# A change to a kernel

A Trainium2 kernel in raw Bass. Each change is traced through the code before it is run; then its result is given, and at the end why.

## The inputs

From the reference program:

~~~python
kernel_name = 'mk_seq_postln_d2_jaxref_r8_ebc5c9'
~~~

The reference program's inputs, by name, type and shape:

~~~text
L0_attn_x: float32 [16, 256, 128]
L0_attn_W_in: float32 [256, 128]
L0_attn_b_in: float32 [256]
L0_attn_conv_w: float32 [256, 1, 4]
L0_attn_conv_b: float32 [256]
L0_attn_W_x: float32 [64, 256]
L0_attn_b_x: float32 [64]
L0_attn_W_dt: float32 [64, 256]
L0_attn_b_dt: float32 [64]
L0_attn_A_log: float32 [64]
L0_attn_D_mat: float32 [64, 256]
L0_attn_W_out: float32 [128, 256]
L0_attn_b_out: float32 [128]
L0_ffn_router_gate: float32 [8, 128]
L0_ffn_w_gate: float32 [8, 512, 128]
L0_ffn_router_up: float32 [8, 128]
L0_ffn_w_up: float32 [8, 512, 128]
L0_ffn_router_down: float32 [8, 512]
L0_ffn_w_down: float32 [8, 128, 512]
L1_attn_ln_gamma: float32 [128]
L1_attn_ln_beta: float32 [128]
L1_attn_W_in: float32 [512, 128]
L1_attn_conv_w: float32 [256, 1, 4]
L1_attn_conv_b: float32 [256]
L1_attn_W_out: float32 [128, 256]
L1_attn_A: float32 [16, 16]
L1_attn_Bm: float32 [16, 256]
L1_attn_Cm: float32 [16, 256]
L1_ffn_Wqkv: float32 [6, 128, 3072]
L1_ffn_q_scale: float32 [6, 64]
L1_ffn_k_scale: float32 [6, 64]
L1_ffn_Wo: float32 [6, 1024, 128]
L1_ffn_ln_g: float32 [6, 128]
L1_ffn_ln_b: float32 [6, 128]
L1_ffn_W1: float32 [6, 128, 682]
L1_ffn_b1: float32 [6, 682]
L1_ffn_W2: float32 [6, 341, 128]
L1_ffn_b2: float32 [6, 128]
~~~

## The kernel

This version passes the check below. Parts that the changes do not touch are left out, as marked.

~~~python
from contextlib import ExitStack
import numpy as np
import concourse.bass as bass
from concourse import mybir
F32 = mybir.dt.float32
BF16 = mybir.dt.bfloat16
I32 = mybir.dt.int32
U32 = mybir.dt.uint32
ALU = mybir.AluOpType
ACT = mybir.ActivationFunctionType
AX = mybir.AxisListType
NSEQ, L, D, P = 16, 256, 128, 128
T = L // P
# ... lines 14 to 17 left out
NE, FI = 8, 512
CF = FI // P
DEPTH, HEADS, HD, WIN = 6, 16, 64, 32
NW = L // WIN
NG = 4
# ... lines 23 to 25 left out
EPS = 1e-5
ROUNDS = 3
RS = 1 + 4 * ROUNDS
VRS = 3 + 3 * ROUNDS
MAGIC = float(0x5F3759DF)
class Steps:
    def __init__(self, ctx, nc, name, steps):
        self.sem = ctx.enter_context(nc.semaphore(name))
        self.index, k = {}, 0
        for s in steps.split():
            s, _, m = s.partition("*")
            k += int(m or 1)
            self.index[s] = k
        self.per = k
    def passed(self, n):
        return n * self.per
    def at(self, step, n, back=0):
        return n * self.per + (self.index[step] - back)
def later(n):
    return not isinstance(n, int) or n > 0
def each_sequence(eng, body):
    body(0)
    with eng.Fori(1, NSEQ) as s:
        body(s)
def at_rest(eng):
    eng.nop(nofuse=True)
def newton_rsqrt(eng, st, n, step, y, var, h, t):
    def own(k):
        count = st.at(step, n, RS - k)
        if not isinstance(count, int) or count > 0:
            eng.wait_ge(st.sem, count)
            at_rest(eng)
    own(0)
    eng.tensor_scalar(h, var, -0.5, 0.0, ALU.mult, ALU.add).then_inc(st.sem, 1)
    for r in range(ROUNDS):
        if r:
            own(1 + 4 * r)
        eng.tensor_tensor(t, y, y, ALU.mult).then_inc(st.sem, 1)
        own(2 + 4 * r)
        eng.tensor_tensor(t, t, h, ALU.mult).then_inc(st.sem, 1)
        own(3 + 4 * r)
        eng.tensor_scalar(t, t, 1.0, 1.5, ALU.mult, ALU.add).then_inc(st.sem, 1)
        own(4 + 4 * r)
        eng.tensor_tensor(y, y, t, ALU.mult).then_inc(st.sem, 1)
def vector_rsqrt(v, st, n, step, y, var, h, t):
    def own(k):
        v.wait_ge(st.sem, st.at(step, n, VRS - k))
    own(0)
    v.tensor_scalar(y.bitcast(I32), var.bitcast(I32), 1, None, ALU.logical_shift_right).then_inc(st.sem, 1)
    v.tensor_scalar(h, var, -0.5, None, ALU.mult).then_inc(st.sem, 1)
    own(1)
    v.tensor_scalar(y.bitcast(I32), y.bitcast(I32), -1.0, MAGIC, ALU.mult, ALU.add).then_inc(st.sem, 1)
    for r in range(ROUNDS):
        own(3 + 3 * r)
        v.tensor_tensor(t, y, y, ALU.mult).then_inc(st.sem, 1)
        own(4 + 3 * r)
        v.tensor_tensor(t, t, h, ALU.mult).then_inc(st.sem, 1)
        own(5 + 3 * r)
        v.scalar_tensor_tensor(y, t, 1.5, y, ALU.add, ALU.mult).then_inc(st.sem, 1)
def layernorm_stats(v, st, n, src, stats, mv, step_in):
    for t in range(T):
        v.bn_stats(stats[:, t, :], src(t)).then_inc(st.sem, 1)
    v.wait_ge(st.sem, st.at(step_in + "bn", n))
    at_rest(v)
    for t in range(T):
        v.bn_aggr(mv[:, t, :], stats[:, t, :]).then_inc(st.sem, 1)
def rsqrt_seed(v, st, n, pre, var, bits):
    v.tensor_scalar(bits, var, 1, None, ALU.logical_shift_right).then_inc(st.sem, 1)
    v.wait_ge(st.sem, st.at(pre + "sh", n))
    v.tensor_scalar(bits, bits, -1.0, MAGIC, ALU.mult, ALU.add).then_inc(st.sem, 1)
def program(nc, I, out):
    top = ExitStack()
    with top:
        X = top.enter_context(nc.sbuf_tensor("X", [P, NSEQ, T, D], F32))
        ident = top.enter_context(nc.sbuf_tensor("ident", [P, P], F32))
# ... lines 101 to 104 left out
def tools(nc):
    ctx = ExitStack()
    def sb(name, shape, dt=F32):
        return ctx.enter_context(nc.sbuf_tensor(name, shape, dt))
    def ps(name, shape, dt=F32):
        return ctx.enter_context(nc.psum_tensor(name, shape, dt))
    return ctx, sb, ps
def ssm_phase(nc, I, X, ident):
    ctx, sb, ps = tools(nc)
    with ctx:
# ... lines 115 to 131 left out
        xst = sb("a_xst", [P, 2, L])
# ... lines 133 to 141 left out
        stats = sb("a_stats", [P, T, 6])
        mv = sb("a_mv", [P, T, 2])
        ve = sb("a_ve", [P, T])
        y = sb("a_y", [P, T])
        h = sb("a_h", [P, T])
        tt = sb("a_t", [P, T])
# ... lines 148 to 150 left out
        pu = ps("a_pu", [S0, 512])
        pz = ps("a_pz", [P, 512])
        loaded = ctx.enter_context(nc.semaphore("a_loaded"))
# ... lines 154 to 159 left out
        va = Steps(ctx, nc, "a_va", "pre rel wx om dbx scan res bn*2 ag*2 ve sh sd out*2")
        aa = Steps(ctx, nc, "a_aa", "xpad abs exp ln dA")
        ga = Steps(ctx, nc, "a_ga", f"stage rs*{RS}")
        LOADS = 11
        block = ctx.enter_context(nc.Block())
        @block.sync
        def _(e):
            for dst, src in [(ident[:, :], I["ident"]), (win[:, :, :], I["a_win"]), (wxd[:, :, :], I["a_wxd"]),
                             (cw[:, :, :], I["a_cw"]), (bias_in[:, :, :], I["a_bias_in"]), (svec[:, :], I["a_svec"]),
                             (dmt[:, :, :], I["a_dmt"]), (wot[:, :, :], I["a_wot"]), (bout[:, :], I["a_bout"]),
                             (ind[:, :], I["ind"]), (ones[:, :], I["ones"])]:
                e.dma_start(dst, src).then_inc(loaded, 16)
            e.dma_start(X[:, :, :, :], I["x"]).then_inc(xl, 16)
        @block.gpsimd
        def _(e):
            e.memset(xpad[:, :, 0:TAPS - 1], 0.0).then_inc(gset, 1)
            e.wait_ge(xl, 16)
            def sequence(s):
                if later(s):
                    e.wait_ge(pe.sem, pe.passed(s))
                at_rest(e)
                e.tensor_copy(xst[:, 0, :], X[:, s, :, :].rearrange("p t d -> p (t d)")).then_inc(ga.sem, 1)
                e.wait_ge(va.sem, va.at("sd", s))
                at_rest(e)
                newton_rsqrt(e, ga, s, "rs", y[:, :], ve[:, :], h[:, :], tt[:, :])
            each_sequence(e, sequence)
        @block.vector
        def _(e):
            e.wait_ge(loaded, 16 * LOADS)
            for c in range(CI):
                for k in range(TAPS):
                    e.tensor_scalar(scaled[:, c, k, :], wxd[:, c, :], cw[:, c, k:k + 1], None, ALU.mult).then_inc(vset, 1)
                e.tensor_scalar(bsc[:, c, 0:TAPS], cw[:, c, :], bias_in[:, c, 0:1], None, ALU.mult).then_inc(vset, 1)
# ... lines 193 to 197 left out
            e.tensor_copy(wzo[:, :], pf[0:S0, 0:D]).then_inc(vset, 1)
            e.wait_ge(aset, 1)
            e.tensor_scalar(aneg[:, 0:1], ealog[:, :], -1.0, None, ALU.mult).then_inc(vset, 1)
            e.wait_ge(vset, CI * (TAPS + 2) + 4)
            e.reciprocal(aneg[:, 1:2], aneg[:, 0:1]).then_inc(vset, 1)
            e.wait_ge(vset, CI * (TAPS + 2) + 5)
            def sequence(s):
                e.wait_ge(pe.sem, pe.at("u", s))
                if later(s):
                    e.wait_ge(aa.sem, aa.passed(s))
                e.tensor_scalar(pre[:, 0, :], pu[:, 0:L], svec[:, 0:1], None, ALU.add).then_inc(va.sem, 1)
                e.wait_ge(aa.sem, aa.at("ln", s))
                e.scalar_tensor_tensor(dt_[:, :], pre[:, 0, :], 0.0, pre[:, 3, :], ALU.max, ALU.add).then_inc(va.sem, 1)
                e.tensor_scalar(wx[:, :], pu[:, L:2 * L], svec[:, 1:2], aneg[:, 1:2], ALU.add, ALU.mult).then_inc(va.sem, 1)
                e.wait_ge(aa.sem, aa.at("dA", s))
                e.tensor_scalar(om[:, :], dA[:, :], -1.0, 1.0, ALU.mult, ALU.add).then_inc(va.sem, 1)
                e.wait_ge(va.sem, va.at("om", s))
                e.tensor_tensor(dbx[:, :], om[:, :], wx[:, :], ALU.mult).then_inc(va.sem, 1)
                e.wait_ge(va.sem, va.at("dbx", s))
                e.tensor_tensor_scan(z[:, 0, :], dA[:, :], dbx[:, :], 0.0, ALU.mult, ALU.add).then_inc(va.sem, 1)
                e.wait_ge(pe.sem, pe.at("y", s))
                e.tensor_tensor(res[:, :, :], X[:, s, :, :], pz[:, 0:L].rearrange("p (t d) -> p t d", t=T), ALU.add)\
                    .then_inc(va.sem, 1)
                e.wait_ge(va.sem, va.at("res", s))
                layernorm_stats(e, va, s, lambda t: res[:, t, :], stats, mv, "")
                e.wait_ge(va.sem, va.at("ag", s))
                e.tensor_scalar(ve[:, :], mv[:, :, 1], EPS, None, ALU.add).then_inc(va.sem, 1)
                e.wait_ge(va.sem, va.at("ve", s))
                rsqrt_seed(e, va, s, "", ve[:, :].bitcast(I32), y[:, :].bitcast(I32))
                e.wait_ge(ga.sem, ga.at("rs", s))
                for t in range(T):
                    e.tensor_scalar(X[:, s, t, :], res[:, t, :], mv[:, t, 0:1], y[:, t:t + 1], ALU.subtract, ALU.mult)\
                        .then_inc(va.sem, 1)
            each_sequence(e, sequence)
        @block.scalar
        def _(e):
            e.wait_ge(loaded, 16 * LOADS)
            e.activation(ealog[:, :], svec[:, 2:3], ACT.Exp).then_inc(aset, 1)
            e.wait_ge(gset, 1)
            e.wait_ge(vset, CI * (TAPS + 2) + 5)
            def sequence(s):
                e.wait_ge(pe.sem, pe.at("xt", s))
                e.activation(xpad[:, 0, TAPS - 1:], px[:, 0:L], ACT.Copy).then_inc(aa.sem, 1)
                e.wait_ge(va.sem, va.at("pre", s))
                e.activation(pre[:, 1, :], pre[:, 0, :], ACT.Abs).then_inc(aa.sem, 1)
                e.wait_ge(aa.sem, aa.at("abs", s))
                e.activation(pre[:, 2, :], pre[:, 1, :], ACT.Exp, scale=-1.0).then_inc(aa.sem, 1)
                e.wait_ge(aa.sem, aa.at("exp", s))
                e.activation(pre[:, 3, :], pre[:, 2, :], ACT.Ln, bias=1.0).then_inc(aa.sem, 1)
                e.wait_ge(va.sem, va.at("rel", s))
                e.activation(dA[:, :], dt_[:, :], ACT.Exp, scale=aneg[:, 0:1]).then_inc(aa.sem, 1)
            each_sequence(e, sequence)
        @block.tensor
        def _(e):
            e.wait_ge(loaded, 16 * LOADS)
            e.wait_ge(vset, CI * (TAPS + 2))
            for k in range(TAPS):
                for c in range(CI):
                    e.matmul(pf[:, k * P:(k + 1) * P], win[:, c, :], scaled[:, c, k, :], start=c == 0, stop=c == CI - 1)
            for c in range(CI):
                m = e.matmul(pb[:, 0:2 * S0], bsc[:, c, :], wxd[:, c, :], start=c == 0, stop=c == CI - 1)
            m.then_inc(pset, 1)
            e.wait_ge(vset, CI * (TAPS + 2) + 2)
            for c in range(CI):
                m = e.matmul(pf[0:S0, 0:D], dmt[:, c, :], wot[:, c, :], start=c == 0, stop=c == CI - 1)
            m.then_inc(pset, 1)
            e.wait_ge(vset, CI * (TAPS + 2) + 3)
            def sequence(s):
                e.wait_ge(ga.sem, ga.at("stage", s))
                if later(s):
                    e.wait_ge(aa.sem, aa.passed(s))
                for t in range(T):
                    m = e.transpose(px[:, t * P:(t + 1) * P], xst[:, 0, t * P:(t + 1) * P], ident[:, :])
                m.then_inc(pe.sem, 1)
                e.wait_ge(aa.sem, aa.at("xpad", s))
                for a in range(2):
                    o = pu[:, a * L:(a + 1) * L]
                    for k in range(TAPS):
                        e.matmul(o, fused[:, k, a * S0:(a + 1) * S0], xpad[:, 0, k:k + L], start=k == 0, stop=False)
                    m = e.matmul(o, beta[:, a * S0:(a + 1) * S0], ind[:, :], start=False, stop=True)
                m.then_inc(pe.sem, 1)
                e.wait_ge(va.sem, va.at("scan", s))
                for t in range(T):
                    o = pz[:, t * P:(t + 1) * P]
                    e.matmul(o, z[:, 0, t * P:(t + 1) * P], wzo[:, :], start=True, stop=False)
                    m = e.matmul(o, ones[:, :], bout[:, :], start=False, stop=True)
                m.then_inc(pe.sem, 1)
            each_sequence(e, sequence)
def moe_phase(nc, I, X, ident):
    ctx, sb, ps = tools(nc)
    with ctx:
        wg = sb("b_wg", [P, NE, FI])
        wu = sb("b_wu", [P, NE, FI])
        wd = sb("b_wd", [P, CF, NE * D])
# ... lines 292 to 298 stand in the diff
        ix = sb("b_ix", [P, 3 * T, 8], U32)
        ixf = sb("b_ixf", [P, 3 * T, 8])
        df = sb("b_df", [P, 3 * T])
        ex = sb("b_ex", [P, 3 * T])
        sm = sb("b_sm", [P, 3 * T])
        pr = sb("b_pr", [P, 2, 3 * T])
        oh = sb("b_oh", [P, 3 * T, NE])
# ... lines 306 to 313 stand in the diff
        mv = sb("b_mv", [P, T, 2])
        ve = sb("b_ve", [P, T])
# ... lines 316 to 334 stand in the diff
                             (wg[:, :, :], I["b_wg"]), (wu[:, :, :], I["b_wu"]), (wd[:, :, :], I["b_wd"])]:
# ... lines 336 to 476 stand in the diff
    with ctx:
        winT = sb("c_winT", [P, 2 * DI])
        winu = sb("c_winu", [P, CI, D])
        cwb = sb("c_cwb", [P, TAPS, DI])
        cvb = sb("c_cvb", [P, CI])
        gb = sb("c_gb", [P, 2])
        wot = sb("c_wot", [P, CI, D])
        am = sb("c_am", [S1, NK, 2, S1])
        bmT = sb("c_bmT", [P, CI, S1])
        cm = sb("c_cm", [S1, DI])
        wc = sb("c_wc", [P, TAPS, DI])
        bw = sb("c_bw", [P, S1])
        xh = sb("c_xh", [P, T, D])
        xn = sb("c_xn", [P, TAPS - 1 + L])
        sg = sb("c_sg", [P, CI, L])
        sz = sb("c_sz", [P, CI, L])
        st = [sb("c_st0", [S1, L]), sb("c_st1", [S1, L])]
        yT = sb("c_yT", [P, CI, L])
        res = sb("c_res", [P, T, D])
        stats = sb("c_stats", [P, T, 6])
        mv = sb("c_mv", [P, 2, T, 2])
        ve = sb("c_ve", [P, 2, T])
        y = sb("c_y", [P, 2, T])
        h = sb("c_h", [P, T])
        tt = sb("c_t", [P, T])
        px = ps("c_px", [P, 512])
        pc = ps("c_pc", [P, CI, L])
        pz = ps("c_pz", [P, CI, L])
        pst = [ps("c_ps0", [S1, 512]), ps("c_ps1", [S1, 512])]
        pk = ps("c_pk", [P, CI, L])
        po = ps("c_po", [P, 512])
        loaded = ctx.enter_context(nc.semaphore("c_loaded"))
        vset = ctx.enter_context(nc.semaphore("c_vset"))
        pset = ctx.enter_context(nc.semaphore("c_pset"))
        gset = ctx.enter_context(nc.semaphore("c_gset"))
        pe = Steps(ctx, nc, "c_pe", f"xt v conv z dbl*{NK} k y")
        va = Steps(ctx, nc, "c_va", f"Ibn*2 Iag*2 Ive Ish Isd xh*2 v0 hd*{NK} ad*{NK} kc ky res bn*2 ag*2 ve sh sd out*2"
                   .replace(f"hd*{NK} ad*{NK}", " ".join(f"hd{k} ad{k}" for k in range(NK))))
        aa = Steps(ctx, nc, "c_aa", "xn sg*2 sz")
        ga = Steps(ctx, nc, "c_ga", f"Irs*{RS} rs*{RS}")
        LOADS = 9
        block = ctx.enter_context(nc.Block())
        @block.sync
        def _(e):
            for dst, src in [(winT[:, :], I["c_winT"]), (winu[:, :, :], I["c_winu"]),
                             (cwb[:, :, :], I["c_cw"].to_broadcast([P, TAPS, DI])),
                             (cvb[:, :], I["c_cvb"]), (gb[:, :], I["c_gb"]), (wot[:, :, :], I["c_wot"]),
                             (am[:, 0, :, :], I["c_am"]), (bmT[:, :, :], I["c_bmT"]), (cm[:, :], I["c_cm"])]:
                e.dma_start(dst, src).then_inc(loaded, 16)
        @block.gpsimd
        def _(e):
            e.memset(xn[:, 0:TAPS - 1], 0.0).then_inc(gset, 1)
            def sequence(s):
                e.wait_ge(va.sem, va.at("Isd", s))
                at_rest(e)
                newton_rsqrt(e, ga, s, "Irs", y[:, 0, :], ve[:, 0, :], h[:, :], tt[:, :])
                e.wait_ge(va.sem, va.at("sd", s))
                e.wait_ge(ga.sem, ga.at("Irs", s))
                at_rest(e)
                newton_rsqrt(e, ga, s, "rs", y[:, 1, :], ve[:, 1, :], h[:, :], tt[:, :])
            each_sequence(e, sequence)
        @block.vector
        def _(e):
            e.wait_ge(loaded, 16 * LOADS)
            for k in range(TAPS):
                e.tensor_tensor(wc[:, k, :], winT[:, 0:DI], cwb[:, k, :], ALU.mult).then_inc(vset, 1)
# ... lines 543 to 548 left out
            def sequence(s):
                layernorm_stats(e, va, s, lambda t: X[:, s, t, :], stats, mv[:, 0, :, :], "I")
                e.wait_ge(va.sem, va.at("Iag", s))
                e.tensor_scalar(ve[:, 0, :], mv[:, 0, :, 1], EPS, None, ALU.add).then_inc(va.sem, 1)
                e.wait_ge(va.sem, va.at("Ive", s))
                rsqrt_seed(e, va, s, "I", ve[:, 0, :].bitcast(I32), y[:, 0, :].bitcast(I32))
                e.wait_ge(ga.sem, ga.at("Irs", s))
                for t in range(T):
                    e.tensor_scalar(xh[:, t, :], X[:, s, t, :], mv[:, 0, t, 0:1], y[:, 0, t:t + 1], ALU.subtract, ALU.mult)\
                        .then_inc(va.sem, 1)
                e.wait_ge(pe.sem, pe.at("v", s))
                e.tensor_copy(st[0][:, :], po[0:S1, 0:L]).then_inc(va.sem, 1)
                for k in range(NK):
                    a, b, d = st[k % 2], st[(k + 1) % 2], 1 << k
# ... lines 563 to 565 left out
                    e.tensor_tensor(b[:, d:L], pst[k % 2][:, 0:L - d], a[:, d:L], ALU.add).then_inc(va.sem, 1)
                e.wait_ge(aa.sem, aa.at("sg", s))
                e.wait_ge(pe.sem, pe.at("k", s))
                e.tensor_tensor(yT[:, :, :], pk[:, :, :], sg[:, :, :], ALU.add).then_inc(va.sem, 1)
                e.wait_ge(va.sem, va.at("kc", s))
                e.wait_ge(aa.sem, aa.at("sz", s))
                e.tensor_tensor(yT[:, :, :], yT[:, :, :], sz[:, :, :], ALU.mult).then_inc(va.sem, 1)
                e.wait_ge(pe.sem, pe.at("y", s))
                e.scalar_tensor_tensor(res[:, :, :], X[:, s, :, :], 2.0, po[:, 0:L].rearrange("p (t d) -> p t d", t=T),
                                       ALU.mult, ALU.add).then_inc(va.sem, 1)
                e.wait_ge(va.sem, va.at("res", s))
                layernorm_stats(e, va, s, lambda t: res[:, t, :], stats, mv[:, 1, :, :], "")
                e.wait_ge(va.sem, va.at("ag", s))
                e.tensor_scalar(ve[:, 1, :], mv[:, 1, :, 1], EPS, None, ALU.add).then_inc(va.sem, 1)
                e.wait_ge(va.sem, va.at("ve", s))
                rsqrt_seed(e, va, s, "", ve[:, 1, :].bitcast(I32), y[:, 1, :].bitcast(I32))
                e.wait_ge(ga.sem, ga.at("rs", s))
                for t in range(T):
                    e.tensor_scalar(X[:, s, t, :], res[:, t, :], mv[:, 1, t, 0:1], y[:, 1, t:t + 1], ALU.subtract, ALU.mult)\
# ... lines 585 to 587 left out
        def _(e):
            e.wait_ge(loaded, 16 * LOADS)
            e.wait_ge(gset, 1)
            def sequence(s):
                e.wait_ge(pe.sem, pe.at("xt", s))
                e.activation(xn[:, TAPS - 1:], px[:, 0:L], ACT.Identity, bias=gb[:, 1:2], scale=gb[:, 0:1]).then_inc(aa.sem, 1)
                e.wait_ge(pe.sem, pe.at("conv", s))
                for c in range(CI):
                    e.activation(sg[:, c, :], pc[:, c, :], ACT.Silu, bias=cvb[:, c:c + 1]).then_inc(aa.sem, 1)
                e.wait_ge(pe.sem, pe.at("z", s))
                e.activation(sz[:, :, :], pz[:, :, :], ACT.Sigmoid).then_inc(aa.sem, 1)
            each_sequence(e, sequence)
        @block.tensor
        def _(e):
            e.wait_ge(loaded, 16 * LOADS)
# ... lines 603 to 611 left out
            def sequence(s):
# ... lines 613 to 616 left out
                e.wait_ge(aa.sem, aa.at("xn", s))
# ... lines 618 to 640 left out
def transformer_phase(nc, I, X, ident, out):
    ctx, sb, ps = tools(nc)
    ORDER = [1, 3, 5, 7, 0, 2, 4, 6]
    N = HEADS * HD
    with ctx:
# ... lines 646 to 671 left out
        V = [sb(f"V{i}", [P, T, 2, N]) for i in range(2)]
        mx = sb("mx", [P, NG, NW])
        sm = sb("sm", [P, NG, NW])
# ... lines 675 to 680 left out
        stats = sb("stats", [P, T, 6])
        mv = sb("mv", [P, T, 2])
        ve = sb("ve", [P, T])
# ... lines 684 to 700 left out
        sem = {k: ctx.enter_context(nc.semaphore(k)) for k in
               ("const_loaded", "wqkv_loaded", "wo_loaded", "mlp_loaded", "rows_loaded", "v_setup", "g_setup",
                "tables", "v_shifted", "end_v", "stored")}
# ... lines 704 to 708 left out
        va = Steps(ctx, nc, "dve_a", f"rd0 rd1 mn0 nw0*{VRS} qn0 qn1 cs0 sn0*2 cs1 sn1*2 rd2 rd3 mn1 nw1*{VRS} "
                   "qn2 cs2 sn2*2 qn3 cs3 sn3*2")
        ga = Steps(ctx, nc, "pool_a", "st ad0 ad1 ad2 ad3")
# ... lines 712 to 718 left out
        block = ctx.enter_context(nc.Block())
        layer0 = {}
        def passes(run, eng):
# ... lines 722 to 742 left out
            last = DEPTH * NSEQ
# ... lines 744 to 746 left out
        def _(e):
            for dst, src in [(tab[:, :, :, :], I["tab"]), (mask[:, :], I["mask"]), (ones[:, :], I["ones"])]:
                e.dma_start(dst, src).then_inc(sem["const_loaded"], 16)
# ... lines 750 to 760 left out
            def run(A, B, C):
# ... lines 762 to 785 left out
            e.wait_ge(sem["end_v"], 4 + 3 * NSEQ * T)
            e.dma_start(out, X[:, :, :, :]).then_inc(sem["stored"], 16)
            e.wait_ge(sem["stored"], 16)
        @block.gpsimd
        def _(e):
# ... lines 791 to 795 left out
            def run(A, B, C):
                if A:
                    n, s, par, l = A
                    if not layer0["now"]:
                        e.wait_ge(vc.sem, vc.at("add", n - NSEQ))
                    if later(n):
                        e.wait_ge(pa.sem, pa.at("xt", n - 1))
# ... lines 803 to 808 left out
                        e.wait_ge(pc.sem, pc.at("xt", n - 1))
                    at_rest(e)
                    e.tensor_copy(yin[:, :], X[:, s, :, :].rearrange("p t d -> p (t d)")).then_inc(gc.sem, 1)
                def add(u):
# ... lines 813 to 819 left out
                    e.wait_ge(vc.sem, vc.at("sd", C[0]))
# ... lines 821 to 831 left out
        def _(e):
# ... lines 833 to 839 left out
            def run(A, B, C):
# ... lines 841 to 913 left out
                        e.wait_ge(vc.sem, vc.at("ag", c))
                        e.tensor_scalar(ve[:, :], mv[:, :, 1], EPS, None, ALU.add).then_inc(vc.sem, 1)
                        e.wait_ge(vc.sem, vc.at("ve", c))
# ... lines 917 to 919 left out
                        e.wait_ge(gc.sem, gc.at("rs", C[0]))
# ... lines 921 to 961 left out
            e.wait_ge(vc.sem, vc.at("add", DEPTH * NSEQ - 1))
            e.tensor_tensor(X0[:, :, :, :], X0[:, :, :, :], X[:, :, :, :], ALU.add).then_inc(ev, 1)
            e.wait_ge(ev, 1)
            xf = X0[:, :, :, :].rearrange("p s t d -> p (s t) d")
# ... lines 966 to 981 left out
        def _(e):
            e.wait_ge(sem["g_setup"], 6)
            def run(A, B, C):
                def copy_m(kind, u):
                    if A:
                        n, s, par, l = A
                        for i, half in enumerate("ab"):
# ... lines 989 to 992 left out
                            if kind == "v":
                                dst, src = V[par][:, u, 0, i * 512:(i + 1) * 512], pM[i][:, :]
                            else:
# ... lines 996 to 998 left out
                                src = pM[i][:, :].rearrange("p (c t) -> p c t", c=4)
# ... lines 1000 to 1031 left out
                    e.wait_ge(pa.sem, pa.at("xt", A[0]))
# ... lines 1033 to 1038 left out
                    e.wait_ge(pc.sem, pc.at("xt", C[0]))
# ... lines 1040 to 1070 left out
        def _(e):
# ... lines 1072 to 1079 left out
            def run(A, B, C):
# ... lines 1081 to 1091 left out
                    e.wait_ge(ga.sem, ga.at("st", n))
# ... lines 1093 to 1190 left out
                    e.wait_ge(gc.sem, gc.at("st", c))
                    if later(c):
                        e.wait_ge(vc.sem, vc.at("add", c - 1))
# ... lines 1194 to 1200 left out
                    e.wait_ge(sc.sem, sc.at("sh", c))
# ... lines 1202 to 1266 left out
def layout(i):
# ... lines 1268 to 1314 left out
    a["iota"] = np.tile(np.arange(NE, dtype=f), (P, 1))
# ... lines 1316 to 1338 left out
    I = {k: nc.dram_tensor("in_" + k, v.shape, mybir.dt.from_np(v.dtype), kind="ExternalInput").ap() for k, v in arrays.items()}
# ... lines 1340 to 1343 left out
~~~

## The check

Each version is built for the chip and then run in the instruction-level simulator with its race detector on. The run must end, and the outputs must be finite and agree with the reference within bounds. A version can fail by a data race, a semaphore race, a deadlock, NaN or inf, wrong values, a read of memory that it has not written, or a refusal by the build. The simulator fills memory that was never written with NaN and refuses most reads of bytes that still belong to an earlier tile.

## Change 1, to the kernel above

~~~diff
--- before.py
+++ after.py
@@ -292,7 +292,7 @@
         rgu = sb("b_rgu", [P, 2 * NE])
         rd = sb("b_rd", [P, CF, NE])
         iota = sb("b_iota", [P, NE])
-        xst = sb("b_xst", [P, L])
+        xst = [sb(f"b_xst{i}", [P, L]) for i in range(2)]
         xT = sb("b_xT", [P, L])
         lg = sb("b_lg", [P, 3 * T, NE])
         mx = sb("b_mx", [P, 3 * T, 8])
@@ -306,8 +306,8 @@
         o2 = sb("b_o2", [P, 3 * T, NE])
         cb = sb("b_cb", [P, 3 * T, NE])
         xc = sb("b_xc", [P, T, 2 * NE, D])
-        xcT = sb("b_xcT", [P, 2 * NE, L])
-        sig = sb("b_sig", [P, CF, L])
+        xcT = [sb(f"b_xcT{i}", [P, 2 * NE, L]) for i in range(2)]
+        sig = sb("b_sig", [P, CF * L])
         it = sb("b_it", [P, CF, L])
         acc = sb("b_acc", [P, T, D])
         stats = sb("b_stats", [P, T, 6])
@@ -316,19 +316,30 @@
         y = sb("b_y", [P, T])
         h = sb("b_h", [P, T])
         tt = sb("b_t", [P, T])
-        pg = ps("b_pg", [P, CF, L])
-        pu = ps("b_pu", [P, CF, L])
-        pd = ps("b_pd", [P, NE, D])
+        pg = ps("b_pg", [P, CF * L])
+        pu = ps("b_pu", [P, CF * L])
+        pd = ps("b_pd", [P, NE * D])
         pm = [ps("b_pm0", [P, 512]), ps("b_pm1", [P, 512])]
+        pdown = [pg, pd]
         loaded = ctx.enter_context(nc.semaphore("b_loaded"))
-        pe = Steps(ctx, nc, "b_pe", "xt lg ct*16 g u ld d*2")
-        route = "mx{0}*{1} ix{0}*{1} xf{0} df{0} sm{0} p0{0} p1{0} oh{0}*{1} o2{0}*{1} cb{0}"
-        va = Steps(ctx, nc, "b_va", "lc " + route.format("g", 2 * T) + f" xc*{T * 2 * NE} gu ldc "
-                   + route.format("d", T) + f" acc*{T * NE} bn*2 ag*2 ve sh sd out*2")
-        aa = Steps(ctx, nc, "b_aa", "xT exg ctc*16 sig exd")
-        ga = Steps(ctx, nc, "b_ga", f"stage rs*{RS}")
+        route = "mx*{0} ix*{0} xf df sm p0 p1 oh*{0} o2*{0} cb"
+        pr_ = Steps(ctx, nc, "b_pe_r", f"xt lg ct*{2 * NE}")
+        vr = Steps(ctx, nc, "b_dve_r", "lc " + route.format(2 * T) + f" xc*{T * 2 * NE}")
+        ar = Steps(ctx, nc, "b_act_r", f"xT ex ctc*{2 * NE}")
+        gr = Steps(ctx, nc, "b_pool_r", "st")
+        pm_ = Steps(ctx, nc, "b_pe_m", "g*2 u ld d0 d1")
+        vm = Steps(ctx, nc, "b_dve_m", "gu lc " + route.format(T) + f" acc0*{NE} acc1*{NE} bn*2 ag*2 ve nw*{VRS} out*2")
+        am_ = Steps(ctx, nc, "b_act_m", "sig*2 ex")
         LOADS = 6
         block = ctx.enter_context(nc.Block())
+        def passes(run, eng):
+            run((0, 0), None)
+            run((1, 1), (0, 0))
+            with eng.Fori(0, (NSEQ - 2) // 2) as i:
+                for p in range(2):
+                    n = 2 * i + (2 + p)
+                    run((n, p), (n - 1, 1 - p))
+            run(None, (NSEQ - 1, 1))
         @block.sync
         def _(e):
             for dst, src in [(rgu[:, :], I["b_rgu"]), (iota[:, :], I["iota"]), (rd[:, :, :], I["b_rd"]),
@@ -336,141 +347,195 @@
                 e.dma_start(dst, src).then_inc(loaded, 16)
         @block.gpsimd
         def _(e):
-            def sequence(s):
-                if later(s):
-                    e.wait_ge(pe.sem, pe.passed(s))
-                if later(s):
-                    e.wait_ge(va.sem, va.passed(s))
+            def run(R, M):
+                if R:
+                    n, p = R
+                    if not isinstance(n, int) or n >= 2:
+                        e.wait_ge(vm.sem, vm.at("acc1", n - 2))
+                        at_rest(e)
+                    e.tensor_copy(xst[p][:, :], X[:, n, :, :].rearrange("p t d -> p (t d)")).then_inc(gr.sem, 1)
+            passes(run, e)
+        @block.vector
+        def _(e):
+            e.wait_ge(loaded, 16 * LOADS)
+            def top2(st, act, n, a, b):
+                e.wait_ge(st.sem, st.at("lc", n))
                 at_rest(e)
-                e.tensor_copy(xst[:, :], X[:, s, :, :].rearrange("p t d -> p (t d)")).then_inc(ga.sem, 1)
-                e.wait_ge(va.sem, va.at("sd", s))
+                for j in range(a, b):
+                    e.max(mx[:, j, :], lg[:, j, :]).then_inc(st.sem, 1)
+                e.wait_ge(st.sem, st.at("mx", n))
                 at_rest(e)
-                newton_rsqrt(e, ga, s, "rs", y[:, :], ve[:, :], h[:, :], tt[:, :])
-            each_sequence(e, sequence)
-        def top2(e, s, q, a, b):
-            at_rest(e)
-            for j in range(a, b):
-                e.max(mx[:, j, :], lg[:, j, :]).then_inc(va.sem, 1)
-            e.wait_ge(va.sem, va.at("mx" + q, s))
-            at_rest(e)
-            for j in range(a, b):
-                e.max_index(ix[:, j, :], mx[:, j, :], lg[:, j, :]).then_inc(va.sem, 1)
-            e.wait_ge(va.sem, va.at("ix" + q, s))
-            e.tensor_copy(ixf[:, a:b, :], ix[:, a:b, :]).then_inc(va.sem, 1)
-            e.tensor_tensor(df[:, a:b], mx[:, a:b, 1], mx[:, a:b, 0], ALU.subtract).then_inc(va.sem, 1)
-            e.wait_ge(aa.sem, aa.at("ex" + q, s))
-            e.tensor_scalar(sm[:, a:b], ex[:, a:b], 1.0, None, ALU.add).then_inc(va.sem, 1)
-            e.wait_ge(va.sem, va.at("sm" + q, s))
-            e.reciprocal(pr[:, 0, a:b], sm[:, a:b]).then_inc(va.sem, 1)
-            e.wait_ge(va.sem, va.at("p0" + q, s))
-            e.tensor_tensor(pr[:, 1, a:b], pr[:, 0, a:b], ex[:, a:b], ALU.mult).then_inc(va.sem, 1)
-            e.wait_ge(va.sem, va.at("p1" + q, s))
-            for j in range(a, b):
-                e.tensor_scalar(oh[:, j, :], iota[:, :], ixf[:, j, 0:1], pr[:, 0, j:j + 1], ALU.is_equal, ALU.mult)\
-                    .then_inc(va.sem, 1)
-            for j in range(a, b):
-                e.tensor_scalar(o2[:, j, :], iota[:, :], ixf[:, j, 1:2], pr[:, 1, j:j + 1], ALU.is_equal, ALU.mult)\
-                    .then_inc(va.sem, 1)
-            e.wait_ge(va.sem, va.at("o2" + q, s))
-            e.tensor_tensor(cb[:, a:b, :], oh[:, a:b, :], o2[:, a:b, :], ALU.add).then_inc(va.sem, 1)
-            e.wait_ge(va.sem, va.at("cb" + q, s))
-        @block.vector
+                for j in range(a, b):
+                    e.max_index(ix[:, j, :], mx[:, j, :], lg[:, j, :]).then_inc(st.sem, 1)
+                e.wait_ge(st.sem, st.at("ix", n))
+                e.tensor_copy(ixf[:, a:b, :], ix[:, a:b, :]).then_inc(st.sem, 1)
+                e.tensor_tensor(df[:, a:b], mx[:, a:b, 1], mx[:, a:b, 0], ALU.subtract).then_inc(st.sem, 1)
+                e.wait_ge(act.sem, act.at("ex", n))
+                e.tensor_scalar(sm[:, a:b], ex[:, a:b], 1.0, None, ALU.add).then_inc(st.sem, 1)
+                e.wait_ge(st.sem, st.at("sm", n))
+                e.reciprocal(pr[:, 0, a:b], sm[:, a:b]).then_inc(st.sem, 1)
+                e.wait_ge(st.sem, st.at("p0", n))
+                e.tensor_tensor(pr[:, 1, a:b], pr[:, 0, a:b], ex[:, a:b], ALU.mult).then_inc(st.sem, 1)
+                e.wait_ge(st.sem, st.at("p1", n))
+                for j in range(a, b):
+                    e.tensor_scalar(oh[:, j, :], iota[:, :], ixf[:, j, 0:1], pr[:, 0, j:j + 1], ALU.is_equal, ALU.mult)\
+                        .then_inc(st.sem, 1)
+                for j in range(a, b):
+                    e.tensor_scalar(o2[:, j, :], iota[:, :], ixf[:, j, 1:2], pr[:, 1, j:j + 1], ALU.is_equal, ALU.mult)\
+                        .then_inc(st.sem, 1)
+                e.wait_ge(st.sem, st.at("o2", n))
+                e.tensor_tensor(cb[:, a:b, :], oh[:, a:b, :], o2[:, a:b, :], ALU.add).then_inc(st.sem, 1)
+                e.wait_ge(st.sem, st.at("cb", n))
+            def run(R, M):
+                if R:
+                    n, p = R
+                    e.wait_ge(pr_.sem, pr_.at("lg", n))
+                    e.tensor_copy(lg[:, 0:2 * T, :], pm[1][:, 0:2 * T * NE].rearrange("p (j n) -> p j n", n=NE))\
+                        .then_inc(vr.sem, 1)
+                    top2(vr, ar, n, 0, 2 * T)
+                    for x in range(2 * NE):
+                        for t in range(T):
+                            j = 2 * t + x // NE
+                            e.tensor_scalar(xc[:, t, x, :], xst[p][:, t * D:(t + 1) * D], cb[:, j, x % NE:x % NE + 1],
+                                            None, ALU.mult).then_inc(vr.sem, 1)
+                if M:
+                    m, p = M
+                    e.wait_ge(am_.sem, am_.at("sig", m))
+                    e.wait_ge(pm_.sem, pm_.at("u", m))
+                    e.tensor_tensor(it[:, :, :].rearrange("p c l -> p (c l)"), pu[:, :], sig[:, :], ALU.mult).then_inc(vm.sem, 1)
+                    e.wait_ge(pm_.sem, pm_.at("ld", m))
+                    e.tensor_copy(lg[:, 2 * T:3 * T, :], pm[1][:, 0:T * NE].rearrange("p (j n) -> p j n", n=NE))\
+                        .then_inc(vm.sem, 1)
+                    top2(vm, am_, m, 2 * T, 3 * T)
+                    for t in range(T):
+                        e.wait_ge(pm_.sem, pm_.at(f"d{t}", m))
+                        for x in range(NE):
+                            if x:
+                                e.wait_ge(vm.sem, vm.at(f"acc{t}", m, NE - x))
+                            e.scalar_tensor_tensor(acc[:, t, :], pdown[t][:, x * D:(x + 1) * D], cb[:, 2 * T + t, x:x + 1],
+                                                   acc[:, t, :] if x else xst[p][:, t * D:(t + 1) * D],
+                                                   ALU.mult, ALU.add).then_inc(vm.sem, 1)
+                    e.wait_ge(vm.sem, vm.at("acc1", m))
+                    layernorm_stats(e, vm, m, lambda t: acc[:, t, :], stats, mv, "")
+                    e.wait_ge(vm.sem, vm.at("ag", m))
+                    e.tensor_scalar(ve[:, :], mv[:, :, 1], EPS, None, ALU.add).then_inc(vm.sem, 1)
+                    vector_rsqrt(e, vm, m, "nw", y[:, :], ve[:, :], h[:, :], tt[:, :])
+                    e.wait_ge(vm.sem, vm.at("nw", m))
+                    for t in range(T):
+                        e.tensor_scalar(X[:, m, t, :], acc[:, t, :], mv[:, t, 0:1], y[:, t:t + 1], ALU.subtract, ALU.mult)\
+                            .then_inc(vm.sem, 1)
+            passes(run, e)
+        @block.scalar
+        def _(e):
+            def run(R, M):
+                if R:
+                    n, p = R
+                    e.wait_ge(pr_.sem, pr_.at("xt", n))
+                    e.activation(xT[:, :], pm[0][:, 0:L], ACT.Copy).then_inc(ar.sem, 1)
+                    e.wait_ge(vr.sem, vr.at("df", n))
+                    e.activation(ex[:, 0:2 * T], df[:, 0:2 * T], ACT.Exp).then_inc(ar.sem, 1)
+                if M:
+                    m, q = M
+                    for j in range(2):
+                        e.wait_ge(pm_.sem, pm_.at("g", m, 1 - j))
+                        if j == 0 and later(m):
+                            e.wait_ge(vm.sem, vm.at("gu", m - 1))
+                        e.activation(sig[:, j * 512:(j + 1) * 512], pg[:, j * 512:(j + 1) * 512], ACT.Silu).then_inc(am_.sem, 1)
+                if R:
+                    for x in range(2 * NE):
+                        e.wait_ge(pr_.sem, pr_.at("ct", n, 2 * NE - 1 - x))
+                        e.activation(xcT[p][:, x, :], pm[x % 2][:, 0:L], ACT.Copy).then_inc(ar.sem, 1)
+                if M:
+                    e.wait_ge(vm.sem, vm.at("df", m))
+                    e.activation(ex[:, 2 * T:3 * T], df[:, 2 * T:3 * T], ACT.Exp).then_inc(am_.sem, 1)
+            passes(run, e)
+        @block.tensor
         def _(e):
             e.wait_ge(loaded, 16 * LOADS)
-            def sequence(s):
-                e.wait_ge(pe.sem, pe.at("lg", s))
-                e.tensor_copy(lg[:, 0:2 * T, :], pm[1][:, 0:2 * T * NE].rearrange("p (j n) -> p j n", n=NE)).then_inc(va.sem, 1)
-                e.wait_ge(va.sem, va.at("lc", s))
-                top2(e, s, "g", 0, 2 * T)
-                for t in range(T):
-                    for r in range(2):
-                        for n in range(NE):
-                            if t == 0 and r == 0 and n == 0:
-                                if later(s):
-                                    e.wait_ge(pe.sem, pe.passed(s))
-                            j = 2 * t + r
-                            e.tensor_scalar(xc[:, t, r * NE + n, :], xst[:, t * D:(t + 1) * D], cb[:, j, n:n + 1],
-                                            None, ALU.mult).then_inc(va.sem, 1)
-                e.wait_ge(aa.sem, aa.at("sig", s))
-                e.wait_ge(pe.sem, pe.at("u", s))
-                e.tensor_tensor(it[:, :, :], pu[:, :, :], sig[:, :, :], ALU.mult).then_inc(va.sem, 1)
-                e.wait_ge(pe.sem, pe.at("ld", s))
-                e.tensor_copy(lg[:, 2 * T:3 * T, :], pm[1][:, 0:T * NE].rearrange("p (j n) -> p j n", n=NE)).then_inc(va.sem, 1)
-                e.wait_ge(va.sem, va.at("ldc", s))
-                top2(e, s, "d", 2 * T, 3 * T)
-                for t in range(T):
-                    e.wait_ge(pe.sem, pe.at("d", s, T - 1 - t))
-                    for n in range(NE):
-                        src = xst[:, t * D:(t + 1) * D] if n == 0 else acc[:, t, :]
-                        if n:
-                            e.wait_ge(va.sem, va.at("acc", s, T * NE - t * NE - n))
-                        e.scalar_tensor_tensor(acc[:, t, :], pd[:, n, :], cb[:, 2 * T + t, n:n + 1], src,
-                                               ALU.mult, ALU.add).then_inc(va.sem, 1)
-                e.wait_ge(va.sem, va.at("acc", s))
-                layernorm_stats(e, va, s, lambda t: acc[:, t, :], stats, mv, "")
-                e.wait_ge(va.sem, va.at("ag", s))
-                e.tensor_scalar(ve[:, :], mv[:, :, 1], EPS, None, ALU.add).then_inc(va.sem, 1)
-                e.wait_ge(va.sem, va.at("ve", s))
-                rsqrt_seed(e, va, s, "", ve[:, :].bitcast(I32), y[:, :].bitcast(I32))
-                e.wait_ge(ga.sem, ga.at("rs", s))
-                for t in range(T):
-                    e.tensor_scalar(X[:, s, t, :], acc[:, t, :], mv[:, t, 0:1], y[:, t:t + 1], ALU.subtract, ALU.mult)\
-                        .then_inc(va.sem, 1)
-            each_sequence(e, sequence)
-        @block.scalar
-        def _(e):
-            def sequence(s):
-                e.wait_ge(pe.sem, pe.at("xt", s))
-                e.activation(xT[:, :], pm[0][:, 0:L], ACT.Copy).then_inc(aa.sem, 1)
-                e.wait_ge(va.sem, va.at("dfg", s))
-                e.activation(ex[:, 0:2 * T], df[:, 0:2 * T], ACT.Exp).then_inc(aa.sem, 1)
-                for n in range(2 * NE):
-                    e.wait_ge(pe.sem, pe.at("ct", s, 2 * NE - 1 - n))
-                    e.activation(xcT[:, n, :], pm[n % 2][:, 0:L], ACT.Copy).then_inc(aa.sem, 1)
-                e.wait_ge(pe.sem, pe.at("g", s))
-                e.activation(sig[:, :, :], pg[:, :, :], ACT.Silu).then_inc(aa.sem, 1)
-                e.wait_ge(va.sem, va.at("dfd", s))
-                e.activation(ex[:, 2 * T:3 * T], df[:, 2 * T:3 * T], ACT.Exp).then_inc(aa.sem, 1)
-            each_sequence(e, sequence)
-        @block.tensor
-        def _(e):
-            e.wait_ge(loaded, 16 * LOADS)
-            def sequence(s):
-                e.wait_ge(ga.sem, ga.at("stage", s))
-                for t in range(T):
-                    m = e.transpose(pm[0][:, t * P:(t + 1) * P], xst[:, t * P:(t + 1) * P], ident[:, :])
-                m.then_inc(pe.sem, 1)
-                e.wait_ge(aa.sem, aa.at("xT", s))
-                for t in range(T):
-                    m = e.matmul(pm[1][:, t * 2 * NE:(t + 1) * 2 * NE], xT[:, t * P:(t + 1) * P], rgu[:, :], start=True, stop=True)
-                m.then_inc(pe.sem, 1)
-                for n in range(2 * NE):
-                    e.wait_ge(va.sem, va.at("xc", s))
-                    if n >= 2:
-                        e.wait_ge(aa.sem, aa.at("ctc", s, 2 * NE + 1 - n))
-                    for t in range(T):
-                        m = e.transpose(pm[n % 2][:, t * P:(t + 1) * P], xc[:, t, n, :], ident[:, :])
-                    m.then_inc(pe.sem, 1)
-                for r, (w, o) in enumerate(((wg, pg), (wu, pu))):
-                    e.wait_ge(aa.sem, aa.at("ctc", s, NE * (1 - r)))
-                    for j in range(CF):
-                        for n in range(NE):
-                            m = e.matmul(o[:, j, :], w[:, n, j * P:(j + 1) * P], xcT[:, r * NE + n, :], start=n == 0, stop=n == NE - 1)
-                    m.then_inc(pe.sem, 1)
-                e.wait_ge(va.sem, va.at("gu", s))
-                for t in range(T):
-                    for j in range(CF):
-                        m = e.matmul(pm[1][:, t * NE:(t + 1) * NE], it[:, j, t * P:(t + 1) * P], rd[:, j, :], start=j == 0, stop=j == CF - 1)
-                m.then_inc(pe.sem, 1)
-                for t in range(T):
-                    if t:
-                        e.wait_ge(va.sem, va.at("acc", s, (T - t) * NE))
-                    for b in range(2):
-                        for j in range(CF):
-                            m = e.matmul(pd[:, 4 * b:4 * b + 4, :].rearrange("p n d -> p (n d)"), it[:, j, t * P:(t + 1) * P],
-                                         wd[:, j, b * 512:(b + 1) * 512], start=j == 0, stop=j == CF - 1)
-                    m.then_inc(pe.sem, 1)
-            each_sequence(e, sequence)
+            def run(R, M):
+                def r_xt():
+                    if R:
+                        n, p = R
+                        e.wait_ge(gr.sem, gr.at("st", n))
+                        if later(n):
+                            e.wait_ge(ar.sem, ar.at("ctc", n - 1))
+                        for t in range(T):
+                            m = e.transpose(pm[0][:, t * P:(t + 1) * P], xst[p][:, t * P:(t + 1) * P], ident[:, :])
+                        m.then_inc(pr_.sem, 1)
+                def r_lg():
+                    if R:
+                        n, p = R
+                        e.wait_ge(ar.sem, ar.at("xT", n))
+                        if not isinstance(n, int) or n >= 2:
+                            e.wait_ge(vm.sem, vm.at("lc", n - 2))
+                        for t in range(T):
+                            m = e.matmul(pm[1][:, t * 2 * NE:(t + 1) * 2 * NE], xT[:, t * P:(t + 1) * P], rgu[:, :],
+                                         start=True, stop=True)
+                        m.then_inc(pr_.sem, 1)
+                def r_ct(a, b):
+                    if R:
+                        n, p = R
+                        for x in range(a, b):
+                            e.wait_ge(vr.sem, vr.at("xc", n, T * (2 * NE - 1 - x)))
+                            if x >= 2:
+                                e.wait_ge(ar.sem, ar.at("ctc", n, 2 * NE + 1 - x))
+                            for t in range(T):
+                                m = e.transpose(pm[x % 2][:, t * P:(t + 1) * P], xc[:, t, x, :], ident[:, :])
+                            m.then_inc(pr_.sem, 1)
+                def m_experts(r, a, b):
+                    if M:
+                        m, p = M
+                        w, o = ((wg, pg), (wu, pu))[r]
+                        if a == 0:
+                            if r == 0:
+                                e.wait_ge(ar.sem, ar.at("ctc", m))
+                                if later(m):
+                                    e.wait_ge(vm.sem, vm.at("acc0", m - 1))
+                            elif later(m):
+                                e.wait_ge(vm.sem, vm.at("gu", m - 1))
+                        for j in range(a, b):
+                            for x in range(NE):
+                                last = e.matmul(o[:, j * L:(j + 1) * L], w[:, x, j * P:(j + 1) * P], xcT[p][:, r * NE + x, :],
+                                                start=x == 0, stop=x == NE - 1)
+                            if j == CF - 1 or (r == 0 and j == 1):
+                                last.then_inc(pm_.sem, 1)
+                def m_ld():
+                    if M:
+                        m, p = M
+                        e.wait_ge(vm.sem, vm.at("gu", m))
+                        if R:
+                            e.wait_ge(ar.sem, ar.at("ctc", R[0]))
+                        for t in range(T):
+                            for j in range(CF):
+                                last = e.matmul(pm[1][:, t * NE:(t + 1) * NE], it[:, j, t * P:(t + 1) * P], rd[:, j, :],
+                                                start=j == 0, stop=j == CF - 1)
+                        last.then_inc(pm_.sem, 1)
+                def m_down(t):
+                    if M:
+                        m, p = M
+                        if t and later(m):
+                            e.wait_ge(vm.sem, vm.at("acc1", m - 1))
+                        for b in range(2):
+                            for j in range(CF):
+                                last = e.matmul(pdown[t][:, b * 512:(b + 1) * 512], it[:, j, t * P:(t + 1) * P],
+                                                wd[:, j, b * 512:(b + 1) * 512], start=j == 0, stop=j == CF - 1)
+                        last.then_inc(pm_.sem, 1)
+                r_xt()
+                m_experts(0, 0, 2)
+                r_lg()
+                m_experts(0, 2, 4)
+                m_experts(1, 0, 1)
+                r_ct(0, 4)
+                m_experts(1, 1, 2)
+                r_ct(4, 8)
+                m_experts(1, 2, 3)
+                r_ct(8, 12)
+                m_experts(1, 3, 4)
+                r_ct(12, 16)
+                m_ld()
+                m_down(0)
+                m_down(1)
+            passes(run, e)
 def ssm2_phase(nc, I, X, ident):
     ctx, sb, ps = tools(nc)
     NK = 8
~~~

### Trace

1. Hunks in order.
 - Hunk 1: `xst` becomes two buffers of [128, 256].
 - Hunk 2: `xcT` becomes two buffers; `sig` is flattened to [128, 1024].
 - Hunk 3: `pg`, `pu`, `pd` are flattened; `pdown = [pg, pd]`. Semaphores become `pr_`, `vr`, `ar`, `gr` (routing) and `pm_`, `vm`, `am_` (experts). `passes` runs R of sequence n beside M of n-1.
 - Hunk 4: the GpSimd, DVE, ACT and PE bodies are rewritten. GpSimd only stages. The inverse root moves to `vector_rsqrt`. PE interleaves routing transposes with expert matmuls.

2. Space. SBUF grows by 16 KiB (`xcT`) plus 1 KiB (`xst`). The large visible tensors are X 16, wg/wu/wd 48, xc 16, xcT 32, sig and it 8, and about 5 of others, near 125 KiB, far below the limit of about 208. PSUM: `pg`, `pu` and `pd` are 1024 fp32, two banks each, and `pm` has one each: 8 banks, as before. Expert outputs `o[:, j * L:(j + 1) * L]` take 256 columns and never straddle a bank; down outputs take 512. Legal.

3. Pass indices. Prologue: R=0; then R=1 with M=0. `Fori(0, 7)` gives n = 2i+2+p, so 2..15, with M = n-1 of parity 1-p. Epilogue: M=15, parity 1. Every sequence gets R once and M once, with parity n mod 2. In the DVE body `m, p = M` overwrites p only after R's uses, so `xst[p]` in the accumulation is m's buffer.

4. Step counts against increments.
 - `pr_`: xt 1, lg 1, ct 16.
 - `vr`: lc 1; the route is 4+4+5+4+4+1 = 22; xc 32; total 55.
 - `ar`: xT, ex, ctc 16.
 - `pm_`: `if j == CF - 1 or (r == 0 and j == 1)` gives g at j=1 and j=3, u once, then ld, d0, d1: 6.
 - `vm`: gu, lc, route 14, acc 8+8, bn 2, ag 2, ve 1, nw 12, out 2 = 51.
 - `am_`: 2+1.

 `vector_rsqrt` emits 3+3*3 = 12, matching VRS. Each semaphore is raised by one engine, in step order, so no foreign increment can meet a wait.

5. Is `xst[p]` overwritten too soon? GpSimd for n waits `vm.at("acc1", n - 2)`. The last reader of sequence n-2 is the first operation of acc1; PE's transpose and DVE's xc reads precede it through lg, ct and ctc. Closed. The X read at n precedes the DVE write of `X[:, n]` through gr, PE and DVE.

6. `xc` is single. May DVE write xc of n while PE transposes n-1? DVE first waits `pr_.at("lg", n)` = 18n+2, above all 18n increments of earlier ct. Closed. For PE reads, `vr.at("xc", n, T * (2 * NE - 1 - x))` gives 2(x+1) copies, and DVE loops x outside and t inside. x=0 needs 2, x=7 needs 16, x=15 needs 32. The loop order was swapped to match.

7. `pm` banks. r_xt writes `pm[0]` after every ctc of n-1. r_lg writes `pm[1]` after xT n and `vm.at("lc", n - 2)`, the DVE read of the last ld there, issued in tick n-1. ct x=0 writes `pm[0]` after the xT eviction; x=1 writes `pm[1]` after xc, hence after DVE's lc. For x>=2, back 17-x leaves ctc count x-1, so eviction x-2 of the same bank is done. m_ld writes `pm[1]` after ctc of R. In the epilogue R is None: is `pm[1]` free? `m_experts(0, 0, 2)` waited `ctc` of 15, and `gu` of 15 follows DVE's lc of 14. Closed.

8. `pg` now has two uses. Expert r=0 of m waits `acc0` of m-1, DVE's last read of the down result there. ACT's first half reads bank 0 after g count 1 while PE writes j=2,3 in bank 1: separate banks. m_down(0) overwrites `pg` after `gu` of m, and gu itself waited for both sig increments. Closed. While DVE reads `pg` for acc0, PE fills `pd`; that needs `acc1` of m-1, which is waited. The next tick cannot touch `pg` before acc0 ends.

9. `pu` for m waits `gu` of m-1; the four pieces are spread among transposes, and DVE reads after u. Does the start of one j disturb its bank neighbour? By the Trainium skill's PSUM page, first_mm clears bits over a bank's quadrants, not data. Each j finishes its eight matmuls before the next begins, and transposes go to `pm` banks. Finished sums survive.

10. `xcT[p]` written by ACT for n was last read by PE's experts of n-2 in tick n-1. ACT has already waited g of n-1, above u of n-2, before its ctc loop. The other parity is the one PE reads now. `it`: DVE writes after u of m, above d1 of m-1. `sig`: ACT waits `gu` of m-1.

11. DVE's own hazards. The skill's Vector page says a same-engine read after write needs a semaphore. lc, mx, ix, sm, p0, p1, o2, cb, ag, ve, nw are all waited. For acc, back NE-x leaves x done: x=1 needs 1, x=7 needs 7. Reuse of mv, y and acc by the next m follows the wait on `lc` of m+1, above all 51(m+1). cb's routing columns are rewritten after `lg` of n+1, which follows xc of n. The R and M halves of mx, ix, df, ex, cb use disjoint ranges 0:4 and 4:6.

12. `vector_rsqrt`: own(0) equals ve done; own(1) shift done; own(3) h and seed; own(4), own(5), own(6) step by one. Output y, then `vm.at("nw", m)`. Same Newton form with 3 rounds, so values stay. The two layernorm instructions sit after `acc1`.

13. Cycle search, tick n. GpSimd needs acc1 of n-2 (previous DVE tick). PE does xt, first gate half, waits xT (ACT's first action), lg. DVE routes; ACT's ex comes before its sig waits, so DVE gets ex. PE finishes the gate without needing ct; ACT passes sig and reaches ctc. PE's ct x waits eviction x-2, which ACT serves as ct arrives. u is issued before the last ct group; DVE's gu needs only sig and u. ld needs gu and ctc; ACT's second ex comes after ctc and needs df, from ld. d0 and d1 then flow. No wait points to a later item of its own chain. Prologue skips with `later` and `n >= 2` fit: tick 1 has no earlier ld.

14. Remaining operands: `pu[:, :]` and `sig` are both 1024 long against the flattened `it`; one PSUM input per DVE instruction; GpSimd touches SBUF only. Index expressions such as `n - 1` inside the loop rest on the builder; the left-out transformer `passes` appears to be of this kind, and nothing printed shows a refusal.

15. Weighing: no fault found. The riskiest new access is the down product into `pg`, closed by `e.wait_ge(vm.sem, vm.at("gu", m))` before it and `vm.at("acc0", m - 1)` after. The forecast is a pass, with residual risk in a missed cross-engine reuse or the loop expressions.

Verdict before the run: it passes the check (chance of passing: 88 in 100).

### Result

The version passed the check.

## Why change 1 passed

A near version failed with a data race:

~~~text
PsumBankConflict: PSUM bank conflict (core 0): Activation READ(b_pg) and the earlier PE WRITE(b_pg) both use PSUM bank 1, partitions 0-31, and nothing orders them: the earlier instruction is PE instruction #340 and engine Activation is only synchronized with PE instructions through #332.
Prior Instruction I-1880 :  PE Matmult out=[dt.float32@b_pg_set+768:[[1024, 128], [1, 256]]] in=[dt.float32@b_xcT0_set+1792:[[4096, 128], [1, 256]], dt.float32@b_wg_set+3968:[[4096, 128], [1, 128]]] start_tensor_calc=False stop_tensor_calc=True tile_size=(128, 128) tile_position=(0, 0)  update:S[b_pe_m]++1
[cut]
~~~

From that version to this one:

~~~diff
--- before.py
+++ after.py
@@ -328,7 +328,7 @@
         ar = Steps(ctx, nc, "b_act_r", f"xT ex ctc*{2 * NE}")
         gr = Steps(ctx, nc, "b_pool_r", "st")
-        pm_ = Steps(ctx, nc, "b_pe_m", f"g*{CF} u ld d0 d1")
+        pm_ = Steps(ctx, nc, "b_pe_m", "g*2 u ld d0 d1")
         vm = Steps(ctx, nc, "b_dve_m", "gu lc " + route.format(T) + f" acc0*{NE} acc1*{NE} bn*2 ag*2 ve nw*{VRS} out*2")
-        am_ = Steps(ctx, nc, "b_act_m", f"sig*{CF} ex")
+        am_ = Steps(ctx, nc, "b_act_m", "sig*2 ex")
         LOADS = 6
         block = ctx.enter_context(nc.Block())
@@ -437,9 +437,9 @@
                 if M:
                     m, q = M
-                    for j in range(CF):
-                        e.wait_ge(pm_.sem, pm_.at("g", m, CF - 1 - j))
+                    for j in range(2):
+                        e.wait_ge(pm_.sem, pm_.at("g", m, 1 - j))
                         if j == 0 and later(m):
                             e.wait_ge(vm.sem, vm.at("gu", m - 1))
-                        e.activation(sig[:, j * L:(j + 1) * L], pg[:, j * L:(j + 1) * L], ACT.Silu).then_inc(am_.sem, 1)
+                        e.activation(sig[:, j * 512:(j + 1) * 512], pg[:, j * 512:(j + 1) * 512], ACT.Silu).then_inc(am_.sem, 1)
                 if R:
                     for x in range(2 * NE):
@@ -498,5 +498,5 @@
                                 last = e.matmul(o[:, j * L:(j + 1) * L], w[:, x, j * P:(j + 1) * P], xcT[p][:, r * NE + x, :],
                                                 start=x == 0, stop=x == NE - 1)
-                            if r == 0 or j == CF - 1:
+                            if j == CF - 1 or (r == 0 and j == 1):
                                 last.then_inc(pm_.sem, 1)
                 def m_ld():
~~~

The easiest place to break is `pg`, where PE fills four quarters of 256 fp32 columns while ACT evacuates it. The Trainium skill's PSUM page gives 512 fp32 per bank and says two engines may not access one bank and quadrant at once, even at disjoint columns. Quarters 0 and 1 therefore share a bank, as do 2 and 3.

In the near version, `g` counted CF quarters. The message's write at `b_pg_set+768`, with `b_xcT0_set+1792` and `b_wg_set+3968`, is j=3, x=7. Columns 768 to 1023 lie in the second bank of `pg`. ACT was synchronized only through #332, eight matmuls (one NE group) before #340, so through j=2. The reader is likely the Silu of quarter 2.

Quarters 0 and 1 were covered in that tick by another chain: ACT first waits `vr.at("df", n)`, which follows `lg`, issued after `m_experts(0, 0, 2)`. With R absent, as in the last call, that cover is gone (not run).

Here `if j == CF - 1 or (r == 0 and j == 1)` increments `g` once per bank, and `pm_.at("g", m, 1 - j)` guards a 512-column read. While ACT reads one bank, PE can write only the other; refilling with down products waits for `gu`, after both `sig` increments.

On a chip. No chip run of this version is shown, and a pass in the simulator leaves that open.

The trace in hindsight. The forecast was right. Step 8 decided it: "ACT's first half reads bank 0 after g count 1 while PE writes j=2,3 in bank 1: separate banks." Its `gu` and `acc0` waits close the second use of `pg`.

The recounts agree: 55 increments per sequence in `vr`, 51 in `vm`, 18 in `pr_`, 6 in `pm_`.

Step 14 rested on a guess about left-out lines and the builder's index expressions. The result settles that doubt: the build takes `n - 1` and `n - 2` as written. It also settles the cycle search of step 13 for the simulator.

To carry over. When an engine begins evacuating a PSUM tensor while PE is still filling it, check that each semaphore step and each read cover whole 2 KiB banks, and check the pass where a neighbouring stage's waits are absent.
